# A change to a kernel

A Trainium2 kernel in raw Bass. Each change is traced through the code before it is run; then its result is given, and at the end why.

## The inputs

From the reference program:

~~~python
kernel_name = 'mk_lm_tower_d2_tok_ids512_r4_0eac89'
~~~

The reference program's inputs, by name, type and shape:

~~~text
x: int32 [8, 1024]
L0_tok_bin_embeddings: float32 [51, 128]
L0_tok_w1: float32 [1, 128]
L0_tok_b1: float32 [128]
L0_tok_w2: float32 [128, 128]
L0_tok_b2: float32 [128]
L0_attn_ln1_g: float32 [128]
L0_attn_ln1_b: float32 [128]
L0_attn_ln2_g: float32 [128]
L0_attn_ln2_b: float32 [128]
L0_attn_time_decay: float32 [128]
L0_attn_tm_q: float32 [1, 1, 128]
L0_attn_tm_k: float32 [1, 1, 128]
L0_attn_tm_v: float32 [1, 1, 128]
L0_attn_tm_g: float32 [1, 1, 128]
L0_attn_Wq: float32 [128, 128]
L0_attn_Wk: float32 [128, 128]
L0_attn_Wv: float32 [128, 128]
L0_attn_Wg: float32 [128, 128]
L0_attn_Wo: float32 [128, 128]
L0_attn_rms_scale: float32 [128]
L0_attn_W1: float32 [512, 128]
L0_attn_W2: float32 [128, 512]
L0_ffn_Wr: float32 [128, 8]
L0_ffn_W1: float32 [8, 128, 512]
L0_ffn_b1: float32 [8, 512]
L0_ffn_W2: float32 [8, 512, 128]
L0_ffn_b2: float32 [8, 128]
L1_attn_Lambda_re: float32 [128, 64]
L1_attn_Lambda_im: float32 [128, 64]
L1_attn_P: float32 [128, 64, 2]
L1_attn_B: float32 [128, 64, 2]
L1_attn_C: float32 [128, 64, 2]
L1_attn_D: float32 [128]
L1_attn_log_step: float32 [128]
L1_ffn_gate_w: float32 [4, 128]
L1_ffn_thr_w: float32 [1, 128]
L1_ffn_fc1_w: float32 [4, 128, 128]
L1_ffn_lora_A: float32 [4, 128, 16]
L1_ffn_lora_B: float32 [4, 16, 128]
L1_ffn_fc2_w: float32 [4, 128, 128]
~~~

## The kernel

This version passes the check below. Parts that the changes do not touch are left out, as marked.

~~~python
import numpy as np
import concourse.bass as bass
from concourse import mybir
from contextlib import ExitStack
F32 = mybir.dt.float32
I32 = mybir.dt.int32
U32 = mybir.dt.uint32
ALU = mybir.AluOpType
ACT = mybir.ActivationFunctionType
AX = mybir.AxisListType
P = 128
BATCH, SEQ, D = 8, 1024, 128
TILES = SEQ // P
NT = BATCH * TILES
TOK = BATCH * SEQ
HALF = 512
BINS = 51
class Steps:
    def __init__(self, eng, sem, i=0, per=0):
        self.eng, self.sem, self.base, self.per, self.n = eng, sem, i * per, per, 0
    def link(self, ins):
        ins.then_inc(self.sem, 1)
        self.n += 1
        self.eng.wait_ge(self.sem, self.base + self.n)
    def close(self):
        assert self.n == self.per, (self.n, self.per)
USED = []
class Mem:
# ... lines 29 to 31 left out
    def sb(self, name, shape, dt=F32):
        return self.ctx.enter_context(self.nc.sbuf_tensor(f"{self.tag}_{name}", shape, dt))
# ... lines 34 to 39 left out
    def sem(self, name):
        self.sems.append(self.nc.alloc_semaphore(f"{self.tag}_{name}"))
        return self.sems[-1]
# ... lines 43 to 45 left out
def passes(eng, n):
    yield 0
    with eng.Fori(1, n) as i:
        yield i
def pairs(eng, n):
    def both(i, first, last):
        for u in range(2):
            yield i * 2 + u, u, first and u == 0, last and u == 1, first
    yield from both(0, True, False)
    yield from both(1, False, False)
    with eng.Fori(2, n // 2 - 1) as i:
        yield from both(i, False, False)
    yield from both(n // 2 - 1, False, True)
def after(eng, sem, n):
    if not (isinstance(n, int) and n <= 0):
        eng.wait_ge(sem, n)
def spread(ap, n):
    return ap.unsqueeze(2).broadcast_to([ap.shape[0], ap.shape[1], n])
# ... lines 64 to 81 left out
def row_stats(nc, k, stats, mean, rstd, tag):
    with ExitStack() as ctx:
        m = Mem(nc, ctx, tag, k["banks"])
        var, sq = m.sb("var", [P, NT]), m.sb("sq", [P, NT])
        s_dve, s_var, s_guess, s_act = m.sem("dve"), m.sem("var"), m.sem("guess"), m.sem("act")
        with nc.Block() as block:
            @block.vector
            def _(dve):
                st = Steps(dve, s_dve)
                merge_stats(nc, st, stats[:, :, :], mean[:, :], sq[:, :], var[:, :]).then_inc(s_var, 1)
                dve.wait_ge(s_guess, 1)
                refine_root(nc, st, rstd, var, sq)
            @block.scalar
            def _(act):
                nc.scalar.preload_act_table_set("natural_log_exp_and_others")
                act.wait_ge(s_var, 1)
                guess_root(nc, act, rstd, var, s_guess, s_act, 0)
def load_constants(nc, w, k):
    with ExitStack() as ctx:
        m = Mem(nc, ctx, "ld", k["banks"])
        s_in, s_ps, s_cp = m.sem("in"), m.sem("turned"), m.sem("copied")
        s_id = m.sem("identity")
        raw = m.sb("raw", [P, 24, P])
        rows = [m.ps((P, P)) for i in range(2)]
# ... lines 106 to 116 left out
            def _(sp):
                for j, (src, dst) in enumerate(jobs):
                    sp.dma_start(raw[0:src.shape[0], j, 0:src.shape[1]], src).then_inc(s_in, 16)
                for j, n in enumerate(vectors):
                    sp.dma_start(raw[j:j + 1, len(jobs), :], w[n].rearrange("(a c) -> a c", a=1)).then_inc(s_in, 16)
                for j, n in enumerate(tms):
                    sp.dma_start(raw[len(vectors) + j:len(vectors) + j + 1, len(jobs), :],
                                 w[n].rearrange("a b c -> (a b) c")).then_inc(s_in, 16)
                sp.wait_ge(s_id, 4)
                sp.dma_start(k["bins"][0:BINS, 0:P], w["L0_tok_bin_embeddings"]).then_inc(s_in, 16)
                sp.dma_start(k["bins"][64:64 + BINS, P:2 * P], w["L0_tok_bin_embeddings"]).then_inc(s_in, 16)
                sp.wait_ge(s_in, 16 * (len(jobs) + nvec + 2))
            @block.gpsimd
            def _(pool):
                nc.gpsimd.memset(k["ones"][:, :], 1.0).then_inc(s_id, 1)
                nc.gpsimd.memset(k["neg_half"][:, :], -0.5).then_inc(s_id, 1)
                nc.gpsimd.memset(k["bins"][:, :], 0.0).then_inc(s_id, 1)
                nc.gpsimd.memset(k["row0"][:, :], 0.0).then_inc(s_id, 1)
                pool.wait_ge(s_id, 4)
                nc.gpsimd.memset(k["row0"][0:1, :], 1.0)
                nc.gpsimd.affine_select(out=k["ident"][:, :], in_=k["ones"][:, :], compare_op=ALU.is_equal,
                                        fill=0.0, base=0, pattern=[[-1, P]], channel_multiplier=1).then_inc(s_id, 1)
            every = jobs + [(None, k["cols"][:, 0:nvec])]
            @block.tensor
            def _(pe):
                pe.wait_ge(s_id, 5)
                pe.wait_ge(s_in, 16 * (len(jobs) + nvec + 2))
                for j, (src, dst) in enumerate(every):
                    n = src.shape[0] if src is not None else nvec
                    if j >= 2:
                        pe.wait_ge(s_cp, j - 1)
                    nc.tensor.transpose(rows[j % 2][:, 0:n], raw[0:n, j, :], k["ident"][0:n, 0:n]).then_inc(s_ps, 1)
            @block.vector
            def _(dve):
                for j, (src, dst) in enumerate(every):
                    n = src.shape[0] if src is not None else nvec
                    dve.wait_ge(s_ps, j + 1)
                    nc.vector.tensor_copy(dst, rows[j % 2][:, 0:n]).then_inc(s_cp, 1)
def embed_tokens(nc, w, k, H, stats):
    with ExitStack() as ctx:
# ... lines 157 to 169 left out
        ex = [m.sb(f"ex{u}", [P, 4, 64]) for u in range(2)]
# ... lines 171 to 175 left out
        pa = m.ps()
# ... lines 177 to 179 left out
        s_in, s_f, s_w, s_wc = m.sem("in"), m.sem("float"), m.sem("weights"), m.sem("wcopied")
        s_tok = [m.sem(f"tok{c}") for c in range(4)]
        (s_relu, s_sim, s_sub, s_exp, s_prob, s_pT, s_pTc, s_emb, s_out) = (m.sem(n) for n in (
            "relu", "sim", "sub", "exp", "prob", "pT", "pTc", "emb", "out"))
        s_dve, s_dve2 = m.sem("dve"), m.sem("dve2")
        NG = TOK // HALF
        with nc.Block() as block:
            @block.sync
            def _(sp):
                sp.dma_start(til_i[:, :], w["x"].rearrange("b (t c) -> (b t) c", c=P)).then_inc(s_in, 16)
                sp.dma_start(w1[:, :], w["L0_tok_w1"].rearrange("a c -> c a")).then_inc(s_in, 16)
                sp.dma_start(w2[:, :], w["L0_tok_w2"]).then_inc(s_in, 16)
                sp.dma_start(b2[:, :], w["L0_tok_b2"].rearrange("(c a) -> c a", a=1)).then_inc(s_in, 16)
                x = w["x"].rearrange("b (t c) -> (b t) c", t=1).rearrange("(a b) c -> a (b c)", a=1)
                for c in range(4):
                    part = slice(TOK // 4 * c, TOK // 4 * c + TOK // 4)
                    sp.dma_start(tok[:, part], x[:, part].broadcast_to([P, TOK // 4])).then_inc(s_tok[c], 16)
            @block.tensor
            def _(pe):
# ... lines 199 to 202 left out
                nc.tensor.matmul(pa[:, 0:BINS], w2T[:, :], k["binsT"][:, :], start=True, stop=True).then_inc(s_w, 1)
                nc.tensor.matmul(pa[:, P:P + BINS], b2[:, 0:1].broadcast_to([P, P]), k["binsT"][:, :], start=True, stop=True).then_inc(s_w, 1)
# ... lines 205 to 235 left out
            def _(act):
                def relu(g, u):
                    after(act, s_sim, g - 1)
                    nc.scalar.activation(hT[u][:, :], tok[:, bass.ds(g * HALF, HALF)], ACT.Relu, bias=k["b1"], scale=w1[:, 0:1]).then_inc(s_relu, 1)
                def exponent(g, u):
                    act.wait_ge(s_sub, g + 1)
                    nc.scalar.activation(prob[u][:, :, 1:BINS], ex[u][:, :, 1:BINS], ACT.Exp).then_inc(s_exp, 1)
# ... lines 243 to 245 left out
                def keep(g, u):
                    act.wait_ge(s_emb, g + 1)
                    nc.scalar.copy(H[:, bass.ds(g * 4, 4), :], pe_[u][:, :].rearrange("p (s d) -> p s d", s=4)).then_inc(s_out, 1)
# ... lines 249 to 264 left out
            def _(dve):
# ... lines 266 to 272 left out
                nc.vector.tensor_scalar(live[:, :], pp[0][:, 0:NT], 0.0, None, ALU.not_equal).then_inc(s_wc, 1)
                nc.vector.tensor_scalar(dead[:, :], pp[0][:, 0:NT], 0.0, None, ALU.is_equal).then_inc(s_wc, 1)
                dve.wait_ge(s_w, 4)
                nc.vector.tensor_copy(simw[:, 0:BINS], pa[:, 0:BINS]).then_inc(s_wc, 1)
                nc.vector.tensor_copy(simb[:, 0:BINS], pa[:, P:P + BINS]).then_inc(s_wc, 1)
# ... lines 278 to 297 left out
                def take_stats(g):
                    dve.wait_ge(s_out, g + 1)
# ... lines 300 to 323 left out
NEAR = LEVELS[-1]
# ... lines 325 to 327 left out
def attention_tables():
# ... lines 329 to 334 left out
    up = np.tile(np.arange(P + 1, dtype=np.float32), (P, 1))
    return {"c_see": see.reshape(P, NL * P), "c_heads": blk, "c_pick": pick, "c_up": up, "c_down": up[:, ::-1].copy()}
def double_stats(nc, k, stats, mean, rstd, rstd2):
    with ExitStack() as ctx:
        m = Mem(nc, ctx, "dst", k["banks"])
        var, sq, var2 = (m.sb(n, [P, NT]) for n in ("var", "sq", "var2"))
        s_dve, s_var, s_out = m.sem("dve"), m.sem("var"), m.sem("guess")
        s_act = m.sem("act")
        TT, TS = nc.vector.tensor_tensor, nc.vector.tensor_scalar
        with nc.Block() as block:
            @block.vector
            def _(dve):
# ... lines 347 to 355 left out
                dve.wait_ge(s_out, 1)
# ... lines 357 to 360 left out
                dve.wait_ge(s_out, 2)
# ... lines 362 to 364 left out
            def _(act):
                for j, dst in enumerate((rstd, rstd2)):
                    act.wait_ge(s_var, j + 1)
                    guess_root(nc, act, dst, var2, s_out, s_act, j)
def attention(nc, w, k, H, X2, mean, rstd, stats):
    with ExitStack() as ctx:
# ... lines 371 to 393 left out
        up, down = m.sb("up", [P, P + 1]), m.sb("down", [P, P + 1])
# ... lines 395 to 403 left out
        S = {n: m.sem(n) for n in (
# ... lines 405 to 410 left out
        blocks = lambda t: t.rearrange("p (n c) -> p n c", c=NEAR)
        UNITS, KS = SEQ // UNIT, 2 * (SEQ // UNIT)
        with nc.Block() as block:
            @block.sync
            def _(sp):
                for dst, src in ((see, "c_see"), (heads, "c_heads"), (pick, "c_pick"), (up, "c_up"), (down, "c_down")):
                    sp.dma_start(dst[:, :], w[src]).then_inc(S["in"], 16)
                sp.wait_ge(S["in"], 80)
            @block.gpsimd
            def _(pool):
# ... lines 421 to 426 left out
                def operands(b, first):
# ... lines 428 to 437 left out
                    TT(tiles(qin[:, :]), tiles(q[:, :]), pw[:, 1:P + 1].unsqueeze(1).broadcast_to([P, TILES, P]), ALU.mult).then_inc(S["qin"], 1)
# ... lines 439 to 493 left out
            def _(pe):
# ... lines 495 to 600 left out
                def core(b, first, last):
# ... lines 602 to 607 left out
                    for k_ in range(KS):
                        for name, hs_ in (("A", (0, 1)), ("B", (2, 3))):
                            if k_:
                                pe.wait_ge(S["mask" + name], KS * b + k_)
# ... lines 612 to 645 left out
            def _(dve):
# ... lines 647 to 672 left out
                def operands(b, first):
# ... lines 674 to 698 left out
                    TT(state[:, 1:TILES, :], two_banks(2, P * (TILES - 1)).rearrange("p (n c) -> p n c", c=P),
                       heads[:, :].unsqueeze(1).broadcast_to([P, TILES - 1, P]), ALU.mult).then_inc(S["um"], 1)
# ... lines 701 to 720 left out
                def core(b, last):
                    st = Steps(dve, S["dveC"], b, 1)
                    stm = Steps(dve, S["dveM"], b + 1, 1)
                    for k_ in range(KS):
                        lo, hi = STEP[k_ % 2]
                        for name, h0, h1 in (("A", 0, 2), ("B", 2, HEADS)):
# ... lines 727 to 729 left out
                            TT(pm[k_ % 2][:, h0:h1, :], PS[:, h0:h1, 0:(hi - lo) * P],
                               see[:, P * lo:P * hi].unsqueeze(1).broadcast_to([P, h1 - h0, (hi - lo) * P]), ALU.mult).then_inc(S["mask" + name], 1)
# ... lines 732 to 739 left out
                def add_out(b):
                    dve.wait_ge(S["wo"], b + 1)
                    for j in range(2):
                        n = bass.ds(b * TILES + 4 * j, 4)
                        TT(X2[:, n, :], X2[:, n, :], PS[:, 4 + j, :].rearrange("p (a b) -> p a b", a=4), ALU.add).then_inc(S["x2"], 1)
# ... lines 745 to 762 left out
                    core(b, False)
                add_out(BATCH - 2)
                operands(BATCH - 1, False)
                core(BATCH - 1, True)
                add_out(BATCH - 1)
BF16 = mybir.dt.bfloat16
# ... lines 769 to 775 stand in the diff
        hT = [m.sb(f"hT{u}", [P, HALF]) for u in range(2)]
        hid = [m.sb(f"hid{u}", [P, 4, HALF]) for u in range(2)]
        pt = m.ps()
        pf = [m.ps() for f in range(4)]
# ... lines 780 to 788 stand in the diff
                    after(dve, s_turned, g - 1)
                    for t in range(4):
                        n = g * 4 + t
                        ins = nc.vector.tensor_scalar(xn[u][:, t, :], X2[:, n, :], mean[:, bass.ds(n, 1)], rstd[:, bass.ds(n, 1)],
                                                      ALU.subtract, ALU.mult)
                    ins.then_inc(s_xn, 1)
                def add(g, u):
                    st = Steps(dve, s_dve, g, 1)
                    c = bass.ds(g * 4, 4)
                    st.link(nc.vector.tensor_tensor(H[:, c, :], H[:, c, :], X2[:, c, :], ALU.add))
                    dve.wait_ge(s_down, g + 1)
                    nc.vector.tensor_tensor(H[:, c, :], H[:, c, :], po[u][:, :, :], ALU.add).then_inc(s_out, 1)
                    dve.wait_ge(s_out, g + 1)
# ... lines 802 to 812 left out
            def _(act):
                def keep_turned(g, u):
                    act.wait_ge(s_turned, g + 1)
                    nc.scalar.activation(hT[u][:, :], pt[:, :], ACT.Identity, bias=k["ln2_b"], scale=k["ln2_g"]).then_inc(s_h, 1)
                keep_turned(0, 0)
                for g, u, first, last, lead in pairs(act, G):
                    for f in range(4):
                        act.wait_ge(s_up, 4 * g + f + 1)
                        nc.scalar.activation(hid[u][:, f, :], pf[f][:, :], ACT.Gelu).then_inc(s_gelu, 1)
                    if not last:
                        keep_turned(g + 1, 1 - u)
            @block.tensor
            def _(pe):
                def turn(g, u):
# ... lines 827 to 830 left out
                    ins.then_inc(s_turned, 1)
                def up(g, u):
# ... lines 833 to 836 left out
                def down(g, u):
                    pe.wait_ge(s_gelu, 4 * g + 4)
# ... lines 839 to 845 left out
                for g, u, first, last, lead in pairs(pe, G):
                    up(g, u)
                    if not last:
                        turn(g + 1, 1 - u)
                    if not first:
                        down(g - 1, 1 - u)
                down(G - 1, 1)
def moe_tables():
    tri = np.triu(np.ones((P, P), np.float32), 1)
    nt = np.zeros((P, 2 * NT), np.float32)
    nt[:, 0:NT] = np.arange(NT)
# ... lines 857 to 863 stand in the diff
        before, ids, iota = m.sb("before", [P, P]), m.sb("ids", [P, 2 * NT]), m.sb("iota", [P, P])
        xn = [m.sb(f"xn{u}", [P, 4, P]) for u in range(2)]
        xT = [m.sb(f"xT{u}", [P, HALF]) for u in range(2)]
        E8 = lambda n, dt=F32: m.sb(n, [P, EXPERTS], dt)
        EN = lambda n, dt=F32: m.sb(n, [P, EXPERTS, NT], dt)
        lg, below, mask, eq, pref, tot = EN("lg"), EN("below"), EN("mask"), EN("eq"), EN("pref"), EN("tot")
        expo, prob = EN("expo"), m.sb("prob", [P, NT, EXPERTS])
        part, blk = EN("part"), EN("blk")
        posi, parti, blki = EN("posi", I32), EN("parti", I32), EN("blki", I32)
        mx, cnt, rs, need = E8("mx"), E8("cnt"), E8("rs"), E8("need")
        mx8, dg = m.sb("mx8", [EXPERTS, 1]), m.sb("dg", [EXPERTS, EXPERTS])
        cand, bit, take = E8("cand", I32), E8("bit", I32), E8("take", I32)
        ROUNDS = 31
        bits = m.sb("bits", [P, ROUNDS + 1, EXPERTS], I32)
# ... lines 878 to 885 stand in the diff
        pa, pb, pc, pd = m.ps(), m.ps(), m.ps(), m.ps()
# ... lines 887 to 913 stand in the diff
                def normalise(g, u):
                    after(dve, s_turned, g - 1)
                    after(dve, s_row[u], 8 * (g - u))
                    for t in range(4):
                        n = g * 4 + t
                        ins = nc.vector.tensor_scalar(xn[u][:, t, :], H[:, n, :], mean[:, bass.ds(n, 1)], rstd[:, bass.ds(n, 1)],
# ... lines 920 to 924 left out
                nc.vector.tensor_copy(Wp[:, 0:EXPERTS], Wr[:, :]).then_inc(s_wp, 1)
                normalise(0, 0)
                for g, u, first, last, lead in pairs(dve, G):
# ... lines 928 to 930 left out
                    nc.vector.tensor_copy(lg[:, :, bass.ds(g * 4, 4)], pl[u][:, :, 0:EXPERTS].rearrange("p t e -> p e t")).then_inc(s_lgc, 1)
            @block.scalar
            def _(act):
                for g, u, first, last, lead in pairs(act, G):
                    act.wait_ge(s_turned, g + 1)
                    nc.scalar.copy(xT[u][:, :], pt[u][:, :]).then_inc(s_xT, 1)
            @block.tensor
            def _(pe):
                def turn(g, u):
# ... lines 940 to 943 left out
                    ins.then_inc(s_turned, 1)
                turn(0, 0)
                pe.wait_ge(s_wp, 2)
                for g, u, first, last, lead in pairs(pe, G):
# ... lines 948 to 950 left out
                    after(pe, s_lgc, g - 1)
# ... lines 952 to 955 left out
        with nc.Block() as block:
            @block.tensor
            def _(pe):
                pe.wait_ge(s_dve, 1)
                nc.tensor.transpose(pa[0:EXPERTS, 0:P], mx[:, :], k["ident"][:, :]).then_inc(s_pe, 1)
                pe.wait_ge(s_dve, 3)
                nc.tensor.matmul(pb[:, 0:EXPERTS], k["ones"][0:EXPERTS, :], dg[:, :], start=True, stop=True).then_inc(s_pe, 1)
                pe.wait_ge(s_dve, 5)
# ... lines 964 to 970 stand in the diff
                nc.tensor.matmul(pd[:, :], k["ones"][:, :], flat(eq), start=True, stop=True).then_inc(s_pe, 1)
                pe.wait_ge(s_dve2, 2)
                nc.tensor.matmul(pa[:, :], before[:, :], flat(mask), start=True, stop=True)
                nc.tensor.matmul(pb[:, :], k["ones"][:, :], flat(mask), start=True, stop=True).then_inc(s_pe, 1)
            @block.scalar
            def _(act):
                act.wait_ge(s_dve, 4)
                nc.scalar.activation(flat(expo), flat(below), ACT.Exp, scale=-1.0).then_inc(s_act, 1)
            @block.vector
            def _(dve):
                st = Steps(dve, s_dve)
                st.link(nc.vector.tensor_reduce(mx[:, :], lg[:, :, :], AX.X, ALU.max))
                dve.wait_ge(s_pe, 1)
                st.link(nc.vector.tensor_reduce(mx8[:, :], pa[0:EXPERTS, 0:P], AX.X, ALU.max))
                st.link(nc.vector.tensor_scalar(dg[:, :], k["ident"][0:EXPERTS, 0:EXPERTS], mx8[:, 0:1], None, ALU.mult))
                dve.wait_ge(s_pe, 2)
                nc.vector.tensor_copy(mx[:, :], pb[:, 0:EXPERTS]).then_inc(s_dve3, 1)
                dve.wait_ge(s_dve3, 1)
                st.link(nc.vector.tensor_tensor(below[:, :, :], spread(mx[:, :], NT), lg[:, :, :], ALU.subtract))
                dve.wait_ge(s_act, 1)
                st.link(nc.vector.tensor_reduce(cnt[:, :], expo[:, :, :], AX.X, ALU.add))
                dve.wait_ge(s_pe, 3)
                st.link(nc.vector.reciprocal(rs[:, :], pa[:, 0:EXPERTS]))
                st.link(nc.vector.tensor_tensor(prob[:, :, :], expo[:, :, :].rearrange("p e t -> p t e"),
                                                rs[:, :].unsqueeze(1).broadcast_to([P, NT, EXPERTS]), ALU.mult))
# ... lines 996 to 1006 stand in the diff
                                                           op0=ALU.is_ge, op1=ALU.mult))
                    s2.link(nc.vector.tensor_tensor(cand[:, :], take[:, :], bit[:, :], ALU.bitwise_xor))
                    s2.close()
                T = spread(cand[:, :].bitcast(F32), NT)
                nc.vector.tensor_tensor(eq[:, :, :], below[:, :, :], T, ALU.is_equal)
                st.link(nc.vector.tensor_tensor(mask[:, :, :], below[:, :, :], T, ALU.is_lt))
                nc.vector.tensor_reduce(cnt[:, :], mask[:, :, :], AX.X, ALU.add).then_inc(s_dve2, 1)
                dve.wait_ge(s_pe, 4)
                nc.vector.tensor_scalar(need[:, :], pa[:, 0:EXPERTS], -1.0, float(CAP), ALU.mult, ALU.add)
                def ahead(within, whole):
                    st.link(nc.vector.tensor_copy(flat(tot), whole))
                    for e in range(EXPERTS):
                        ins = nc.vector.tensor_tensor_scan(pref[:, e, :], k["ones"][:, 0:1].broadcast_to([P, NT]), tot[:, e, :], 0.0, ALU.mult, ALU.add)
# ... lines 1020 to 1025 left out
                nc.vector.tensor_tensor(mask[:, :, :], mask[:, :, :], eq[:, :, :], ALU.add).then_inc(s_dve2, 1)
                dve.wait_ge(s_pe, 5)
# ... lines 1028 to 1035 left out
            def _(sp):
                sp.wait_ge(s_dve, 7)
                sp.dma_start(rows_v[:, :, P:ROW], prob[:, :, :]).then_inc(s_in, 16)
                sp.wait_ge(s_in, 80)
        with nc.Block() as block:
            @block.vector
# ... lines 1042 to 1077 stand in the diff
        m = Mem(nc, ctx, "ex", k["banks"])
        two = lambda n: [m.sem(f"{n}{u}") for u in range(2)]
        W1 = [m.sb(f"W1{u}", [P, FF]) for u in range(2)]
        W2 = [m.sb(f"W2{u}", [P, 4, D]) for u in range(2)]
        bs = [m.sb(f"bs{u}", [P, 4]) for u in range(2)]
        b1r, b1 = m.sb("b1r", [EXPERTS * 4, P]), m.sb("b1", [P, EXPERTS * 4])
# ... lines 1084 to 1093 left out
        s_turned, s_selT, s_up, s_gelu, s_down, s_out, s_wt, s_zero = (m.sem(n) for n in (
# ... lines 1095 to 1097 left out
        s_b1 = m.sem("b1")
        with nc.Block() as block:
            @block.sync
            def _(sp):
                sp.dma_start(b1r[:, :], w["L0_ffn_b1"].rearrange("e (f p) -> (e f) p", p=P)).then_inc(s_b1, 16)
            @block.tensor
            def _(pe):
                pe.wait_ge(s_b1, 16)
                nc.tensor.transpose(pt[0][:, 0:EXPERTS * 4], b1r[:, :], k["ident"][0:EXPERTS * 4, 0:EXPERTS * 4]).then_inc(s_b1, 1)
            @block.vector
            def _(dve):
                for u in range(2):
                    nc.vector.memset(b2[u][:, :], 0.0)
                dve.wait_ge(s_b1, 17)
                nc.vector.tensor_copy(b1[:, :], pt[0][:, 0:EXPERTS * 4])
        with nc.Block() as block:
            @block.sync
            def _(sp):
                for e, u, first, last, lead in pairs(sp, EXPERTS):
                    after(sp, s_down, 2 * e - 2)
                    r = bass.ds(e, 1)
                    sp.dma_start(W1[u][:, :], W1_d[r].rearrange("a d f -> (a d) f")).then_inc(s_w[u], 16)
                    sp.dma_start(W2[u][:, :, :], W2_d[r].rearrange("a (f p) d -> p (a f) d", p=P)).then_inc(s_w[u], 16)
                    sp.dma_start(b2[u][0:1, :], w["L0_ffn_b2"][r, :]).then_inc(s_w[u], 16)
                for u in range(2):
                    sp.wait_ge(s_w[u], 48 * EXPERTS // 2)
            @block.gpsimd
            def _(pool):
                def gather(e):
# ... lines 1127 to 1150 stand in the diff
                        dve.wait_ge(s_down, 2 * e + h + 1)
                        for t in range(4):
                            c = 4 * h + t
                            ins = nc.vector.tensor_scalar(y[u][:, c, :], po[h][:, t, :], wt[u][:, c:c + 1], None, ALU.mult)
                        ins.then_inc(s_out, 1)
            @block.scalar
            def _(act):
                def keep_turned(e, u):
                    for h in range(2):
                        act.wait_ge(s_turned, 2 * e + h + 1)
                        nc.scalar.copy(selT[h][:, :], pt[h][:, :]).then_inc(s_selT, 1)
                keep_turned(0, 0)
                for e, u, first, last, lead in pairs(act, EXPERTS):
                    act.wait_ge(s_wt, e + 1)
                    for h in range(2):
                        for f in range(4):
                            act.wait_ge(s_up, 8 * e + 4 * h + f + 1)
                            nc.scalar.activation(hid[h][:, f, :], pf[f][:, :], ACT.Gelu, bias=bs[u][:, f:f + 1]).then_inc(s_gelu, 1)
# ... lines 1169 to 1171 left out
            def _(pe):
                def turn(e, u):
                    pe.wait_ge(s_gather[u], (e - u) * (ADDS // 2) + ADDS)
                    for h in range(2):
# ... lines 1176 to 1178 left out
                        ins.then_inc(s_turned, 1)
                def up(e, u):
# ... lines 1181 to 1186 left out
                def down(e, u):
                    for h in range(2):
                        pe.wait_ge(s_gelu, 8 * e + 4 * h + 4)
# ... lines 1190 to 1202 left out
def reload(nc, H, acc, stats):
    with ExitStack() as ctx:
# ... lines 1205 to 1207 left out
        s_in = [m.sem(f"in{c}") for c in range(CHUNKS)]
        acc_v = acc.rearrange("(n p) c -> p n c", p=P)
        with nc.Block() as block:
            @block.sync
            def _(sp):
                for c in range(CHUNKS):
                    sp.dma_start(H[:, per * c:per * c + per, :], acc_v[:, per * c:per * c + per, :]).then_inc(s_in[c], 16)
            @block.vector
            def _(dve):
                for c in range(CHUNKS):
                    dve.wait_ge(s_in[c], 16)
                    for n in range(per * c, per * c + per):
                        nc.vector.bn_stats(stats[:, n, :], H[:, n, :])
LORA, FEXP, SLOT = 16, 4, 32
def ffn(nc, w, k, H, mean, rstd, out):
    with ExitStack() as ctx:
        m = Mem(nc, ctx, "ff", k["banks"])
        two = lambda n: [m.sem(f"{n}{u}") for u in range(2)]
        ER = FEXP * SLOT
# ... lines 1227 to 1235 left out
        ex = [m.sb(f"ex{u}", [P, 4, FEXP]) for u in range(2)]
        sg = [m.sb(f"sg{u}", [P, 4]) for u in range(2)]
        t4 = [m.sb(f"t4{u}", [P, 4]) for u in range(2)]
        wide = [m.sb(f"wide{u}", [P, 4, ER]) for u in range(2)]
# ... lines 1240 to 1244 left out
        s_in, s_t, s_tc, s_dve = m.sem("in"), m.sem("t"), m.sem("tc"), m.sem("dve")
        (s_xn, s_turned, s_xT, s_fc1, s_hid, s_low, s_lowc, s_gate, s_gatec, s_exp, s_weight, s_wide, s_wT, s_wl, s_o, s_y, s_dve2) = (m.sem(n) for n in (
            "xn", "turned", "xT", "fc1", "hid", "low", "lowc", "gate", "gatec", "exp", "weight", "wide", "wT", "wl", "o", "y", "dve2"))
        s_store = two("store")
        G = NT // 4
        out_v = out.rearrange("b (t p) d -> p (b t) d", p=P)
        with nc.Block() as block:
            @block.sync
            def _(sp):
                for e in range(FEXP):
                    sp.dma_start(raw[:, e, :], w["L1_ffn_fc2_w"][e]).then_inc(s_in, 16)
                sp.dma_start(raw[0:FEXP * LORA, 4, :], w["L1_ffn_lora_B"].rearrange("e r o -> (e r) o")).then_inc(s_in, 16)
                sp.dma_start(raw[0:FEXP, 5, :], w["L1_ffn_gate_w"]).then_inc(s_in, 16)
                sp.dma_start(raw[FEXP:FEXP + 1, 5, :], w["L1_ffn_thr_w"]).then_inc(s_in, 16)
                sp.dma_start(Ar[:, :, :], w["L1_ffn_lora_A"].rearrange("e h r -> h e r")).then_inc(s_in, 16)
                sp.wait_ge(s_in, 128)
            @block.tensor
            def _(pe):
                pe.wait_ge(s_in, 128)
                R_ = FEXP * LORA
                for e in range(FEXP):
                    nc.tensor.transpose(pt[:, P * e:P * e + P], raw[:, e, :], k["ident"][:, :])
                nc.tensor.transpose(pl[:, 0:R_], raw[0:R_, 4, :], k["ident"][0:R_, 0:R_])
                nc.tensor.transpose(pl[:, P:P + FEXP + 1], raw[0:FEXP + 1, 5, :], k["ident"][0:FEXP + 1, 0:FEXP + 1]).then_inc(s_t, 1)
                pe.wait_ge(s_tc, 7)
                for e in range(FEXP):
                    ins = nc.tensor.matmul(pw[SLOT * e:SLOT * e + SLOT, 0:D], BT[:, e, :], fc2T[:, e, :], start=True, stop=True, skip_group_check=True)
                ins.then_inc(s_t, 1)
            @block.vector
            def _(dve):
                for t in (A[:, :, :], BT[:, :, :], gw[:, :]):
                    nc.vector.memset(t, 0.0).then_inc(s_tc, 1)
                dve.wait_ge(s_tc, 3)
                dve.wait_ge(s_t, 1)
                dve.wait_ge(s_in, 128)
                nc.vector.tensor_copy(A[:, :, 0:LORA], Ar[:, :, :]).then_inc(s_tc, 1)
                nc.vector.tensor_copy(fc2T[:, :, :].rearrange("p a b -> p (a b)"), pt[:, :]).then_inc(s_tc, 1)
                nc.vector.tensor_copy(BT[:, :, 0:LORA], pl[:, 0:FEXP * LORA].rearrange("p (e r) -> p e r", e=FEXP)).then_inc(s_tc, 1)
                nc.vector.tensor_copy(gw[:, 0:FEXP + 1], pl[:, P:P + FEXP + 1]).then_inc(s_tc, 1)
                dve.wait_ge(s_t, 2)
                nc.vector.tensor_copy(M[:, :], pw[:, 0:D])
        with nc.Block() as block:
            @block.vector
            def _(dve):
# ... lines 1289 to 1295 left out
                def logits(g, u):
# ... lines 1297 to 1300 left out
                    nc.vector.tensor_copy(lg[u][:, :, FEXP:FEXP + 1], pg[:, :, FEXP:FEXP + 1]).then_inc(s_gatec, 1)
                    st.close()
                def weigh(g, u):
# ... lines 1304 to 1316 left out
                    TT(e_, e_, spread(t_, FEXP), ALU.mult).then_inc(s_weight, 1)
# ... lines 1318 to 1322 left out
                def add(g, u):
                    dve.wait_ge(s_o, g + 1)
                    after(dve, s_store[u], 8 * (g - u))
                    nc.vector.tensor_tensor(yo[u][:, :, :], H[:, bass.ds(g * 4, 4), :], po[u][:, :, :], ALU.add).then_inc(s_y, 1)
                normalise(0, 0)
                for g, u, first, last, lead in pairs(dve, G):
# ... lines 1329 to 1332 left out
                    if not lead:
# ... lines 1334 to 1337 left out
                logits(G - 1, 1)
                add(G - 2, 0)
                weigh(G - 1, 1)
                product(G - 1, 1)
                add(G - 1, 1)
            @block.gpsimd
# ... lines 1344 to 1351 stand in the diff
                    act.wait_ge(s_turned, g + 1)
                    nc.scalar.copy(xT[u][:, :], pt[:, :]).then_inc(s_xT, 1)
                def relu(g, u, experts):
                    for e in experts:
                        act.wait_ge(s_fc1, FEXP * g + e + 1)
                        nc.scalar.activation(hid[u][:, e, :], pf[e % 2][:, :], ACT.Relu).then_inc(s_hid, 1)
                def exponent(g, u):
                    act.wait_ge(s_gatec, g + 1)
                    after(act, s_wide, g - 1)
                    nc.scalar.activation(ex[u][:, :, :], lg[u][:, :, 0:FEXP], ACT.Exp)
                    nc.scalar.activation(sg[u][:, :], lg[u][:, :, FEXP:FEXP + 1].rearrange("p a b -> p (a b)"), ACT.Tanh, scale=0.5).then_inc(s_exp, 1)
# ... lines 1363 to 1379 left out
            def _(pe):
                def turn(g, u):
# ... lines 1382 to 1385 left out
                    ins.then_inc(s_turned, 1)
# ... lines 1387 to 1396 left out
                def ranks(g, u):
                    pe.wait_ge(s_hid, FEXP * g + FEXP)
# ... lines 1399 to 1402 left out
                def turn_weights(g, u):
                    pe.wait_ge(s_wide, g + 1)
# ... lines 1405 to 1428 left out
            def _(sp):
                for g, u, first, last, lead in pairs(sp, G):
                    sp.wait_ge(s_y, g + 1)
                    sp.dma_start(out_v[:, bass.ds(g * 4, 4), :], yo[u][:, :, :]).then_inc(s_store[u], 16)
                for u in range(2):
                    sp.wait_ge(s_store[u], 8 * G)
# ... lines 1435 to 1487 left out
def ssm_kernel(nc, w, k, Kt):
    with ExitStack() as ctx:
# ... lines 1490 to 1511 left out
        pa, pb, pc, pd = m.ps(), m.ps(), m.ps(), m.ps()
        ps = [m.ps((P, LQ, 64)) for u in range(2)]
        s_in, s_pe, s_dve, s_act, s_k = m.sem("in"), m.sem("pe"), m.sem("dve"), m.sem("act"), m.sem("k")
        two = lambda n: [m.sem(f"{n}{u}") for u in range(2)]
        s_guess, s_R = [m.sem(f"guess{u}") for u in range(2)], [m.sem(f"R{u}") for u in range(4)]
        s_S, s_Sc, s_act2, s_dve5 = two("S"), two("Sc"), m.sem("act2"), m.sem("dve5")
        flat = lambda t: t[:, :, :].rearrange("p a b -> p (a b)")
        NLOAD = 15
        with nc.Block() as block:
# ... lines 1521 to 1534 left out
            def _(pe):
                pe.wait_ge(s_in, 16 * 13)
                nc.tensor.transpose(pa[0:64, 0:2], rs[:, :], k["ident"][0:2, 0:2]).then_inc(s_pe, 1)
                pe.wait_ge(s_dve, 2)
# ... lines 1539 to 1546 left out
                ins.then_inc(s_pe, 1)
# ... lines 1548 to 1550 left out
                ins.then_inc(s_pe, 1)
# ... lines 1552 to 1569 left out
                ins.then_inc(s_pe, 1)
            @block.scalar
            def _(act):
                act.wait_ge(s_dve, 1)
                nc.scalar.activation(rsT[:, :], rsT[:, :], ACT.Exp).then_inc(s_act, 1)
# ... lines 1575 to 1592 left out
            def _(dve):
                st = Steps(dve, s_dve)
                dve.wait_ge(s_pe, 1)
                st.link(nc.vector.tensor_copy(rsT[:, :], pa[0:64, 0:2]))
                dve.wait_ge(s_act, 1)
                st.link(nc.vector.tensor_scalar(sb_[:, :, :], spread(rsT[:, :], 64), 0.5, None, ALU.mult))
                dve.wait_ge(s_pe, 2)
# ... lines 1600 to 1643 left out
                dve.wait_ge(s_pe, 3)
                nc.vector.tensor_copy(p512[:, :], pa[0:1, 0:P]).then_inc(s_k, 1)
# ... lines 1646 to 1709 left out
                dve.wait_ge(s_pe, 4)
# ... lines 1711 to 1714 left out
def ssm_convolve(nc, w, k, H, mean, rstd, Kt, stats):
    with ExitStack() as ctx:
# ... lines 1717 to 1733 left out
        s_in, s_f, s_kf, s_dve, s_dve2, s_kc = m.sem("in"), m.sem("f"), m.sem("kf"), m.sem("dve"), m.sem("dve2"), m.sem("kc")
        s_y, s_tile, s_used, s_z, s_zc, s_h, s_prod, s_dve3 = (m.sem(n) for n in ("y", "tile", "used", "z", "zc", "h", "prod", "dve3"))
# ... lines 1736 to 1763 left out
        with nc.Block() as block:
            @block.sync
            def _(sp):
                sp.dma_start(fwd[:, :, :], w["c_fwd"]).then_inc(s_in, 16)
                sp.dma_start(inv[:, :, :], w["c_inv"]).then_inc(s_in, 16)
                sp.wait_ge(s_in, 32)
# ... lines 1770 to 1806 left out
            def _(act):
                for i in passes(act, BATCH // NB):
                    if not isinstance(i, int):
                        act.wait_ge(s_h, i)
                    for j in range(8):
                        act.wait_ge(s_z, 8 * i + j + 1)
                        nc.scalar.copy(Z[j][:, :], pz[j % 4][:, :]).then_inc(s_zc, 1)
            @block.gpsimd
            def _(pool):
                for i in passes(pool, BATCH // NB):
                    for c in range(NF):
                        pool.wait_ge(s_used, NF * i + c + 1)
                        u = c % 2
                        o = lambda p_: YF[:, c, p_, :].rearrange("p (b h) -> p b h", b=NB)
                        nc.gpsimd.tensor_tensor(o(0), T1[u][:, 0], T2[u][:, 1], SUB)
                        nc.gpsimd.tensor_tensor(o(1), T1[u][:, 1], T2[u][:, 0], ADD).then_inc(s_prod, 1)
            @block.vector
            def _(dve):
# ... lines 1825 to 1850 left out
                def products(i, c):
# ... lines 1852 to 1859 left out
                    TT(T2[u][:, :, :, :], src, KB[:, c, :].unsqueeze(1).unsqueeze(1).broadcast_to([P, 2, NB, P]), MUL).then_inc(s_used, 1)
# ... lines 1861 to 1912 left out
def tower(nc, w, out):
    USED.clear()
    rows = nc.dram_tensor("rows", (TOK, ROW), F32).ap()
    acc = nc.dram_tensor("acc", (TOK, D), F32).ap()
    with ExitStack() as ctx:
        m = Mem(nc, ctx, "all")
        k = constants(nc, m)
        H = m.sb("H", [P, NT, D])
        mean, rstd = m.sb("mean", [P, NT]), m.sb("rstd", [P, NT])
        stats = m.sb("stats", [P, NT, 6])
        load_constants(nc, w, k)
        embed_tokens(nc, w, k, H, stats)
        with ExitStack() as ctx2:
# ... lines 1926 to 1936 stand in the diff
        with ExitStack() as ctx2:
            Kt = Mem(nc, ctx2, "ssm").sb("Kt", [P, TILES, P])
            ssm_kernel(nc, w, k, Kt)
            ssm_convolve(nc, w, k, H, mean, rstd, Kt, stats)
        row_stats(nc, k, stats, mean, rstd, "st_ffn")
        ffn(nc, w, k, H, mean, rstd, out)
# ... lines 1943 to 1957 left out
~~~

## The check

Each version is built for the chip and then run in the instruction-level simulator with its race detector on. The run must end, and the outputs must be finite and agree with the reference within bounds. A version can fail by a data race, a semaphore race, a deadlock, NaN or inf, wrong values, a read of memory that it has not written, or a refusal by the build. The simulator fills memory that was never written with NaN and refuses most reads of bytes that still belong to an earlier tile.

## Change 1, to the kernel above

~~~diff
--- before.py
+++ after.py
@@ -769,7 +769,7 @@
 EXPERTS, FF, CAP = 8, 512, 1024
 NBLK = CAP // P
 ROW = P + EXPERTS
-def mlp(nc, w, k, H, X2, mean, rstd, stats):
+def mlp(nc, w, k, H, X2, mean, rstd, stats, acc):
     with ExitStack() as ctx:
         m = Mem(nc, ctx, "mlp", k["banks"])
         xn = [m.sb(f"xn{u}", [P, 4, P]) for u in range(2)]
@@ -780,9 +780,18 @@
         po = [m.ps((P, 4, P)) for u in range(2)]
         s_xn, s_turned, s_h, s_up, s_gelu, s_down, s_out = (m.sem(n) for n in ("xn", "turned", "h", "up", "gelu", "down", "out"))
         s_dve = m.sem("dve")
+        s_acc = [m.sem(f"acc{u}") for u in range(2)]
         reset_used(nc)
         G = NT // 4
+        acc_v = acc.rearrange("(n p) c -> p n c", p=P)
         with nc.Block() as block:
+            @block.sync
+            def _(sp):
+                for g, u, first, last, lead in pairs(sp, G):
+                    sp.wait_ge(s_out, g + 1)
+                    sp.dma_start(acc_v[:, bass.ds(g * 4, 4), :], H[:, bass.ds(g * 4, 4), :]).then_inc(s_acc[u], 16)
+                for u in range(2):
+                    sp.wait_ge(s_acc[u], 8 * G)
             @block.vector
             def _(dve):
                 def normalise(g, u):
@@ -857,7 +866,7 @@
     nt[:, NT:] = np.arange(P)[:, None]
     io = np.zeros((P, P), np.float32) + np.arange(P, dtype=np.float32)
     return {"c_before": tri, "c_ids": nt, "c_iota": io}
-def moe_route(nc, w, k, H, mean, rstd, rows, acc, lists):
+def moe_route(nc, w, k, H, mean, rstd, rows, lists):
     with ExitStack() as ctx:
         m = Mem(nc, ctx, "rt", k["banks"])
         Wr = m.sb("Wr", [P, EXPERTS])
@@ -878,8 +887,8 @@
         onep = [m.sb(f"onep{u}", [P, 8, P], BF16) for u in range(2)]
         wide = [m.sb(f"wide{u}", [P, 8, P], BF16) for u in range(2)]
         iotab = m.sb("iotab", [P, 8, P], BF16)
-        oneb = m.sb("oneb", [P, NT, 8])
-        rhs = m.sb("rhs", [P, NT, 16], BF16)
+        oneb = [m.sb(f"oneb{u}", [P, NT, 8]) for u in range(2)]
+        rhs = [m.sb(f"rhs{u}", [P, NT, 16], BF16) for u in range(2)]
         half_id = m.sb("half_id", [P, 16])
         pt = [m.ps() for u in range(2)]
         pl = [m.ps((P, 4, P)) for u in range(2)]
@@ -887,27 +896,25 @@
         two = lambda n: [m.sem(f"{n}{u}") for u in range(2)]
         s_xn, s_turned, s_xT, s_lg, s_lgc, s_wp = (m.sem(n) for n in ("xn", "turned", "xT", "lg", "lgc", "wp"))
         s_row = two("row")
+        cnt16, ones16 = m.sb("cnt16", [P, EXPERTS], BF16), m.sb("ones16", [P, P], BF16)
         Wp = m.sb("Wp", [P, P])
-        s_in, s_pe, s_dve, s_act, s_acc, s_dve2, s_cnt, s_mask, s_dve3 = (m.sem(n) for n in (
-            "in", "pe", "dve", "act", "acc", "dve2", "cnt", "mask", "dve3"))
+        s_in, s_pe, s_dve, s_act, s_dve2, s_cnt, s_mask, s_dve3 = (m.sem(n) for n in (
+            "in", "pe", "dve", "act", "dve2", "cnt", "mask", "dve3"))
         s_dve3b, s_dve4 = m.sem("dve3b"), m.sem("dve4")
-        s_onep, s_oused, s_wide = m.sem("onep"), m.sem("oused"), m.sem("wide")
+        s_onep, s_oused, s_wide, s_rhs, s_dve5 = (m.sem(n) for n in ("onep", "oused", "wide", "rhs", "dve5"))
         CH = NT // 8
         G = NT // 4
         rows_v = rows.rearrange("(n p) c -> p n c", p=P)
-        acc_v = acc.rearrange("(n p) c -> p n c", p=P)
         with nc.Block() as block:
             @block.sync
             def _(sp):
                 for dst, src in ((Wr, "L0_ffn_Wr"), (before, "c_before"), (ids, "c_ids"), (iota, "c_iota")):
                     sp.dma_start(dst[:, :], w[src]).then_inc(s_in, 16)
-                sp.dma_start(acc_v, H[:, :, :]).then_inc(s_acc, 16)
                 for g, u, first, last, lead in pairs(sp, G):
                     sp.wait_ge(s_xn, g + 1)
                     sp.dma_start(rows_v[:, bass.ds(g * 4, 4), 0:P], xn[u][:, :, :]).then_inc(s_row[u], 16)
                 for u in range(2):
                     sp.wait_ge(s_row[u], 8 * G)
-                sp.wait_ge(s_acc, 16)
                 sp.wait_ge(s_in, 64)
             @block.vector
             def _(dve):
@@ -964,7 +971,7 @@
                 nc.tensor.matmul(pa[:, 0:EXPERTS], k["ones"][:, :], cnt[:, :], start=True, stop=True).then_inc(s_pe, 1)
                 with pe.Fori(0, ROUNDS) as r:
                     pe.wait_ge(s_cnt, r + 1)
-                    nc.tensor.matmul(pb[:, 0:EXPERTS], k["ones"][:, :], cnt[:, :], start=True, stop=True).then_inc(s_mask, 1)
+                    nc.tensor.matmul(pb[:, 0:EXPERTS], ones16[:, :], cnt16[:, :], start=True, stop=True).then_inc(s_mask, 1)
                 pe.wait_ge(s_dve2, 1)
                 nc.tensor.matmul(pa[:, 0:EXPERTS], k["ones"][:, :], cnt[:, :], start=True, stop=True)
                 nc.tensor.matmul(pc[:, :], before[:, :], flat(eq), start=True, stop=True)
@@ -996,11 +1003,13 @@
                 for r in range(ROUNDS):
                     nc.vector.memset(bits[:, r, :], 1 << (ROUNDS - 1 - r))
                 nc.vector.memset(bits[:, ROUNDS, :], 0)
+                nc.vector.memset(ones16[:, :], 1.0)
                 st.link(nc.vector.memset(cand[:, :], 1 << (ROUNDS - 1)))
                 with dve.Fori(0, ROUNDS) as r:
                     s2 = Steps(dve, s_dve3b, r, 3)
                     s2.link(nc.vector.tensor_tensor(mask[:, :, :], below[:, :, :], spread(cand[:, :].bitcast(F32), NT), ALU.is_lt))
-                    nc.vector.tensor_reduce(cnt[:, :], mask[:, :, :], AX.X, ALU.add).then_inc(s_cnt, 1)
+                    with nc.allow_low_precision(reason="counts of up to 64, exact in bfloat16"):
+                        nc.vector.tensor_reduce(cnt16[:, :], mask[:, :, :], AX.X, ALU.add).then_inc(s_cnt, 1)
                     nc.vector.tensor_tensor(take[:, :], cand[:, :], bits[:, r + 1, :], ALU.bitwise_or)
                     dve.wait_ge(s_mask, r + 1)
                     s2.link(nc.vector.scalar_tensor_tensor(out=bit[:, :], in0=pb[:, 0:EXPERTS], scalar=float(CAP), in1=bits[:, r, :],
@@ -1042,36 +1051,46 @@
             def _(dve):
                 nc.vector.tensor_copy(iotab[:, :, :], iota[:, :].unsqueeze(1).broadcast_to([P, 8, P])).then_inc(s_wp, 1)
                 dve.wait_ge(s_wp, 3)
-                for e in passes(dve, EXPERTS):
-                    st = Steps(dve, s_dve4, e, 4)
-                    st.link(nc.vector.tensor_tensor(oneb[:, :, :], iota[:, 0:8].unsqueeze(1).broadcast_to([P, NT, 8]),
+                def blocks(e, u):
+                    st = Steps(dve, s_dve4, e, 1)
+                    st.link(nc.vector.tensor_tensor(oneb[u][:, :, :], iota[:, 0:8].unsqueeze(1).broadcast_to([P, NT, 8]),
                                                     spread(blk[:, e, :], 8), ALU.is_equal))
-                    nc.vector.tensor_tensor(rhs[:, :, 0:8], oneb[:, :, :], spread(ids[:, 0:NT], 8), ALU.mult)
-                    st.link(nc.vector.tensor_tensor(rhs[:, :, 8:16], oneb[:, :, :], spread(ids[:, NT:2 * NT], 8), ALU.mult))
+                    nc.vector.tensor_tensor(rhs[u][:, :, 0:8], oneb[u][:, :, :], spread(ids[:, 0:NT], 8), ALU.mult)
+                    nc.vector.tensor_tensor(rhs[u][:, :, 8:16], oneb[u][:, :, :], spread(ids[:, NT:2 * NT], 8), ALU.mult).then_inc(s_rhs, 1)
+                    st.close()
+                def places(e):
                     for c in range(CH):
                         dve.wait_ge(s_wide, CH * e + c + 1)
                         after(dve, s_oused, CH * e + c - 1)
                         nc.vector.tensor_tensor(onep[c % 2][:, :, :], iotab[:, :, :], wide[c % 2][:, :, :], ALU.is_equal).then_inc(s_onep, 1)
+                def take_list(e, u):
+                    st = Steps(dve, s_dve5, e, 2)
                     dve.wait_ge(s_oused, CH * e + CH)
-                    st.link(nc.vector.tensor_copy(half_id[:, :], pa[:, 0:16]))
+                    st.link(nc.vector.tensor_copy(half_id[:, :], (pa, pb)[u][:, 0:16]))
                     st.link(nc.vector.scalar_tensor_tensor(out=lists[:, e, :], in0=half_id[:, 0:8], scalar=float(P), in1=half_id[:, 8:16],
                                                            op0=ALU.mult, op1=ALU.add))
                     st.close()
+                blocks(0, 0)
+                for e, u, first, last, lead in pairs(dve, EXPERTS):
+                    places(e)
+                    if not last:
+                        blocks(e + 1, 1 - u)
+                    take_list(e, u)
             @block.scalar
             def _(act):
-                for e in passes(act, EXPERTS):
+                for e, u, first, last, lead in pairs(act, EXPERTS):
                     for c in range(CH):
                         after(act, s_onep, CH * e + c - 1)
                         nc.scalar.copy(wide[c % 2][:, :, :], spread(part[:, e, bass.ds(8 * c, 8)], P)).then_inc(s_wide, 1)
             @block.tensor
             def _(pe):
-                for e in passes(pe, EXPERTS):
-                    pe.wait_ge(s_dve4, 4 * e + 2)
+                for e, u, first, last, lead in pairs(pe, EXPERTS):
+                    pe.wait_ge(s_rhs, e + 1)
                     for c in range(CH):
                         pe.wait_ge(s_onep, CH * e + c + 1)
                         for t in range(8):
                             n = 8 * c + t
-                            ins = nc.tensor.matmul(pa[:, 0:16], onep[c % 2][:, t, :], rhs[:, n, :], start=(n == 0), stop=(n == NT - 1))
+                            ins = nc.tensor.matmul((pa, pb)[u][:, 0:16], onep[c % 2][:, t, :], rhs[u][:, n, :], start=(n == 0), stop=(n == NT - 1))
                         ins.then_inc(s_oused, 1)
 def moe_experts(nc, w, k, rows, acc, lists):
     with ExitStack() as ctx:
@@ -1127,24 +1146,33 @@
                     for c in range(NBLK):
                         nc.gpsimd.indirect_dma_start(sel[e % 2][:, c, :], None, rows, bass.IndirectOffsetOnAxis(ap=lists[:, e, c:c + 1], axis=0)
                                                      ).then_inc(s_gather[e % 2], 16)
-                gather(0)
-                gather(1)
-                for e in range(EXPERTS):
+                for e in range(-3, EXPERTS):
+                    if e >= -1 and e + 3 < EXPERTS:
+                        pool.wait_ge(s_turned, 2 * (e + 1) + 2)
+                        pool.wait_ge(s_wt, e + 2)
+                    if e + 3 < EXPERTS:
+                        gather(e + 3)
+                    if e < 0:
+                        continue
                     pool.wait_ge(s_out, 2 * e + 2)
                     if e:
                         pool.wait_ge(s_scatter[1 - e % 2], ADDS * ((e + 1) // 2))
                     for c in range(NBLK):
                         nc.gpsimd.indirect_dma_start(acc, bass.IndirectOffsetOnAxis(ap=lists[:, e, c:c + 1], axis=0), y[e % 2][:, c, :], None,
                                                      compute_op=ALU.add).then_inc(s_scatter[e % 2], 16)
-                    if e + 2 < EXPERTS:
-                        gather(e + 2)
                 pool.wait_ge(s_scatter[1], ADDS * EXPERTS // 2)
             @block.vector
             def _(dve):
-                for e, u, first, last, lead in pairs(dve, EXPERTS):
+                def weights(e, u):
                     dve.wait_ge(s_gather[u], (e - u) * (ADDS // 2) + ADDS)
                     nc.vector.tensor_copy(bs[u][:, :], b1[:, bass.ds(e * 4, 4)])
                     nc.vector.tensor_copy(wt[u][:, :], sel[u][:, :, bass.ds(e + P, 1)].rearrange("p a b -> p (a b)")).then_inc(s_wt, 1)
+                weights(0, 0)
+                for e, u, first, last, lead in pairs(dve, EXPERTS):
+                    after(dve, s_gelu, 8 * e)
+                    after(dve, s_out, 2 * e)
+                    if not last:
+                        weights(e + 1, 1 - u)
                     dve.wait_ge(s_wt, e + 1)
                     after(dve, s_scatter[u], (e - u) * (ADDS // 2))
                     for h in range(2):
@@ -1344,8 +1372,9 @@
             def _(pool):
                 for g, u, first, last, lead in pairs(pool, G):
                     pool.wait_ge(s_weight, g + 1)
-                    nc.gpsimd.tensor_copy(wide[u][:, :, :].rearrange("p t (e r) -> p (t e) r", e=FEXP),
-                                          spread(ex[u][:, :, :].rearrange("p t e -> p (t e)"), SLOT)).then_inc(s_wide, 1)
+                    nc.gpsimd.tensor_tensor(wide[u][:, :, :].rearrange("p t (e r) -> p (t e) r", e=FEXP),
+                                            spread(ex[u][:, :, :].rearrange("p t e -> p (t e)"), SLOT),
+                                            spread(k["ones"][:, 0:4 * FEXP], SLOT), ALU.mult).then_inc(s_wide, 1)
             @block.scalar
             def _(act):
                 def keep_turned(g, u):
@@ -1926,11 +1955,11 @@
             X2 = Mem(nc, ctx2, "x2").sb("X2", [P, NT, D])
             attention(nc, w, k, H, X2, mean, rstd, stats)
             row_stats(nc, k, stats, mean, rstd, "st_mlp")
-            mlp(nc, w, k, H, X2, mean, rstd, stats)
+            mlp(nc, w, k, H, X2, mean, rstd, stats, acc)
         row_stats(nc, k, stats, mean, rstd, "st_moe")
         with ExitStack() as ctx2:
             lists = Mem(nc, ctx2, "moe").sb("lists", [P, EXPERTS, NBLK], U32)
-            moe_route(nc, w, k, H, mean, rstd, rows, acc, lists)
+            moe_route(nc, w, k, H, mean, rstd, rows, lists)
             moe_experts(nc, w, k, rows, acc, lists)
         reload(nc, H, acc, stats)
         row_stats(nc, k, stats, mean, rstd, "st_ssm")
~~~

### Trace

1. Hunks in order.
 - `mlp` gains `acc`, `s_acc[0..1]`, view `acc_v`, and a sync program that stores H to DRAM `acc` in groups of four tiles.
 - `moe_route` loses `acc`, `acc_v`, `s_acc` and the one-shot store. `oneb` and `rhs` become pairs. `cnt16`, `ones16` (BF16), `s_rhs` and `s_dve5` appear.
 - The 31-round search uses `ones16`/`cnt16` into `pb`, with a DVE memset of `ones16` and a reduce into `cnt16`.
 - The list block is split into `blocks`, `places` and `take_list`, run over `pairs`. PE alternates `pa`/`pb`.
 - `moe_experts`: Pool gathers three experts ahead, gated by `s_turned` and `s_wt`. DVE `weights(e+1)` runs one expert ahead, gated by `s_gelu` and `s_out`.
 - `ffn`: the Pool copy into `wide` becomes a multiply by `k["ones"]`.
 - `tower`: call signatures.

2. `mlp` store. SP does `sp.wait_ge(s_out, g + 1)` and then reads H tiles 4g..4g+3. DVE writes them twice in `add`: H+X2 under `st.link`, then H+po with `.then_inc(s_out, 1)`. At g=0 the wait is 1, at g=7 it is 8, at g=15 it is 16. Only the second write raises `s_out`, once per group, so the final value is stored, and each group has its own slice.
 Completion: G = 64/4 = 16, so eight DMAs per parity give 8*16 = 128, and the final wait is `8 * G` = 128. Several DMAs share one semaphore, against which the Trainium skill's DMA page warns for intermediate counts; here only the full total is waited on, so no partial count is used. No printed write of H follows in that Block.

3. Is `acc` complete, and the same data, when used? Its later users are the scatters in `moe_experts` and `reload`, after SP's final waits in `mlp`. `row_stats` writes only `mean`, `rstd` and its scratch, and printed `moe_route` only reads H. The old store held the same H. With `s_acc` removed, its wait `sp.wait_ge(s_acc, 16)` goes too; `s_in` still reaches 64, then 80. This closes.

4. Search rounds. Who writes `ones16` before PE reads it? `nc.vector.memset(ones16[:, :], 1.0)` carries no increment, but the linked memset of `cand` and the reduce that raises `s_cnt` follow it on DVE. PE waits `s_cnt` r+1. The Trainium skill's PSUM page calls the VectorE queue strict FIFO, and between memset and matmul stand two linked DVE instructions whose completion DVE waits for. This closes.
 `cnt16`: round r writes it, PE reads it and raises `s_mask`, DVE waits r+1 before it can reach the next reduce. Round 0 waits 1, round 15 waits 16, round 30 waits 31.
 Values: a count is at most NT = 64, exact in bfloat16; products with 1.0 sum in fp32 to at most 8192. Both operands are BF16, the output stays fp32 in `pb`, and the reduce sits under `allow_low_precision`.
 Does anything now read a stale `cnt`? After the loop DVE rewrites `cnt` in fp32 from the final `mask` and raises `s_dve2`, for which PE waits before its matmul on `cnt`. No. The unlinked memset does not shift `st`, so waits on `s_dve` keep their numbers.

5. List block counts. `blocks` has one link with `Steps(dve, s_dve4, e, 1)`; `take_list` has two with `s_dve5, e, 2`; both `close()` assertions hold. `pairs(.., 8)` yields 0,1 then 2,3, a loop with i=2 (4,5), then 6,7. DVE order: blocks 0; places 0, blocks 1, take 0; places 1, blocks 2, take 1; to places 7, take 7.
 RAW on `rhs`: PE waits `s_rhs` e+1, raised by the second half-write of blocks(e); the first half is the FIFO predecessor of that instruction on DVE.
 WAR on `rhs[1-u]`: blocks(e+1) overwrites what PE read for e-1. Before it, take_list(e-1) waited `s_oused` 8(e-1)+8 = 8e. For e=1: blocks(2) overwrites `rhs[0]` after `s_oused` ≥ 8, all of expert 0. `oneb[1-u]` is covered too, since PE needed the finished `rhs`.

6. PSUM in that block. Could PE restart `pa` for expert 2 while DVE copies expert 0's sums? PE needs `s_rhs` 3, from blocks(2), which follows take_list(0) and its linked copy. It cannot. For expert 1 PE writes `pb`, not the `pa` that DVE reads for expert 0: two separate `m.ps()` allocations. Each expert opens one group with `start=(n == 0)` in its own buffer.
 Does the early `blocks(e+1)` stall anything? It waits only on its own link, and PE for e has `s_rhs` e+1 and all of places(e). `onep` and `wide` keep waits 8e+c-1 and 8e+c+1. No cycle.

7. Pool schedule. e=-3: gather 0. e=-2: gather 1. e=-1: waits `s_turned` 2 and `s_wt` 1, gather 2 into `sel[0]`. e=0: waits 4 and 2, gather 3 into `sel[1]`, then scatter 0 after `s_out` 2. e=3: waits 10 and 5, gather 6 into `sel[0]`. e=4: waits 12 and 6, gather 7. e=5..7: scatters only.
 gather(e+3) overwrites the buffer of expert e+1. Its printed readers are PE turns, two increments per expert, complete at 2(e+1)+2, and DVE `wt`, complete at e+2. Both are waited for.
 Can gather 2 help satisfy a wait meant for gather 0? The `s_gather[0]` waits for expert 0 were passed by PE and DVE before `s_turned` 2 and `s_wt` 1 arrived, so the increments do not mix.

8. `weights` ahead. `weights(e+1, 1-u)` rewrites `bs[1-u]`, read by the Gelus of e-1; `after(dve, s_gelu, 8 * e)` covers all 8e of them. `wt[1-u]` was read by the scaling of e-1; `s_out` 2e covers it. Gather count: weights(1,1) waits 0 + ADDS; weights(2,0) waits 2*(ADDS//2)+ADDS = 2*ADDS, gathers 0 and 2. Expert 7 is prepared at e=6, and e=7 is `last`. ACT's `s_wt` e+1 for e=0 comes from `weights(0, 0)` before the loop.

9. Deadlock there? Pool at e holds scatter e until turn(e+1) and weights(e+1). weights(e+1) needs Gelus and outputs below e and gather e+1, issued two Pool trips earlier. Scaling of e needs scatter e-2, also issued earlier. The PE loop order is left out, but turn(e+1) feeds from gather e+1, and no printed wait on PE names a scatter. No printed chain makes scatter e a precondition of what Pool awaits. The scatter-to-scatter wait is unchanged, so accumulates stay serialised as the DMA page demands.

10. `ffn` multiply. Output [128,16,32]; in0 is `ex` as [128,16] spread by 32; in1 is `k["ones"][:, 0:16]` spread by 32. All are fp32 in SBUF, legal for GpSimd in this multiply; the GPSIMD page bars it from PSUM. `ones` was memset to 1.0 in `load_constants`. The product equals the copy, and `s_weight`/`s_wide` are unchanged.

11. Space: about 4.3 KiB per partition is added in `moe_route`; the growth is small. Nothing found fails. The riskiest access is gather(e+3) into `sel[(e+1) % 2]`, closed by `pool.wait_ge(s_turned, 2 * (e + 1) + 2)` with `pool.wait_ge(s_wt, e + 2)`. The remaining doubt is the unprinted PE loop of `moe_experts`. The forecast is a pass.

Verdict before the run: it passes the check (chance of passing: 88 in 100).

### Result

The version passed the check.

## Why change 1 passed

A near version failed with a data race:

~~~text
RaceCondition: Single-core race (core 0)
WRITE(ex_wt0) without proper synchronization with prior op READ(ex_wt0) which is DVE instruction #1501, but this WRITE is only synchronized with DVE instructions through #1498.
Prior Instruction I-6031 : DVE TensorScalarPtr wait:S[ex_down]>=1 out=[dt.float32@ex_y0_set:[[1024, 128], [1, 128]]] in=[dt.float32@banks_set+3072:[[4096, 128], [1, 128]], dt.float32@ex_wt0_set:[[8, 128], [1, 1]]] op0=AluOpType.mult reverse0=False op1=AluOpType.bypass reverse1=False apply_transpose=False is_tensor_scalar_addr=False is_scalar_tensor_tensor=False is_tensor_tensor_scan=False negate_second_output=False 
[cut]
~~~

From that version to this one:

~~~diff
--- before.py
+++ after.py
@@ -1171,4 +1171,5 @@
                 for e, u, first, last, lead in pairs(dve, EXPERTS):
                     after(dve, s_gelu, 8 * e)
+                    after(dve, s_out, 2 * e)
                     if not last:
                         weights(e + 1, 1 - u)
~~~

The place that the near version broke is `weights(e + 1, 1 - u)`, which now runs an expert ahead and rewrites `wt[1-u]`. The last reader of that buffer is the DVE scaling of expert e-1, which takes `wt[u][:, c:c + 1]` as its pointer scalar.

`after(dve, s_gelu, 8 * e)` covers only ACT's reads of `bs`: the Gelus can be finished while the scaling is not. The line that protects `wt` is `after(dve, s_out, 2 * e)`. The scaling raises `s_out` once per half, twice per expert. At e=1 the wait for 2 covers all of expert 0 before `weights(2, 0)` writes `wt[0]`.

The near version lacks exactly this line. Its message names the earlier read: I-6031, a DVE multiply with `ex_wt0` as scalar and `wait:S[ex_down]>=1`, which is the first column of expert 0's first half. The later WRITE is cut off; it is likely the `wt` copy of `weights(2, 0)`. Synchronisation through #1498 but not #1501 fits waits that reach back only to the earlier weight copy: DVE's own `dve.wait_ge(s_wt, e + 1)` at e=0, and the Gelus, for which ACT waits on the same semaphore.

The rule comes from the message: the checker wants proper synchronization even between two instructions of DVE, when one overwrites what the other reads. No run on a chip is shown.

The trace in hindsight. The forecast was right. Step 8 decided it: "`wt[1-u]` was read by the scaling of e-1; `s_out` 2e covers it" is the hazard of the near run, closed by the line that differs. Step 11 ranked gather(e+3) as the riskiest access; the near run failed on `wt` instead, which step 8 had already closed. Step 9 and the remaining doubt in step 11 rested on the left-out PE loop of `moe_experts`; the pass settles that no deadlock occurs there in the simulator. It also settles the step 4 search and step 10 multiply as far as the check goes.

To carry over. When a per-iteration preparation is moved one trip ahead on an engine, check for each buffer it rewrites that a wait covers that buffer's own last reader, including a reader on the same engine, and not just the reader of a neighbouring buffer.
